# A change to a kernel

A Trainium2 kernel in raw Bass. Each change is traced through the code before it is run; then its result is given, and at the end why.

## The inputs

From the reference program:

~~~python
kernel_name = 'mk_lm_tower_d1_tok_ids512_r4_940e83'
~~~

The reference program's inputs, by name, type and shape:

~~~text
x: int32 [2, 2048]
L0_tok_embed_table: float32 [8000, 128]
L0_tok_conv_w: float32 [128, 3]
L0_tok_gamma: float32 [128]
L0_tok_beta: float32 [128]
L0_attn_ln1_w: float32 [128]
L0_attn_ln1_b: float32 [128]
L0_attn_in_proj_w: float32 [4, 512, 128]
L0_attn_conv_w: float32 [4, 256, 4]
L0_attn_conv_b: float32 [4, 256]
L0_attn_x_proj_w: float32 [4, 40, 256]
L0_attn_dt_proj_w: float32 [4, 256, 8]
L0_attn_dt_proj_b: float32 [4, 256]
L0_attn_A_log: float32 [4, 256, 16]
L0_attn_D_param: float32 [4, 256]
L0_attn_out_proj_w: float32 [4, 128, 256]
L0_attn_block_norm_w: float32 [4, 128]
L0_attn_norm_f_w: float32 [128]
L0_attn_ln2_w: float32 [128]
L0_attn_ln2_b: float32 [128]
L0_attn_fc1_w: float32 [512, 128]
L0_attn_fc1_b: float32 [512]
L0_attn_fc2_w: float32 [128, 512]
L0_attn_fc2_b: float32 [128]
L0_ffn_Wr: float32 [128, 8]
L0_ffn_br: float32 [8]
L0_ffn_W1: float32 [8, 128, 512]
L0_ffn_b1: float32 [8, 512]
L0_ffn_W2: float32 [8, 512, 128]
L0_ffn_b2: float32 [8, 128]
~~~

## The kernel

This version passes the check below. Parts that the changes do not touch are left out, as marked.

~~~python
from contextlib import ExitStack
import concourse.bass as bass
import numpy as np
from concourse import mybir
F32 = mybir.dt.float32
BF16 = mybir.dt.bfloat16
U32 = mybir.dt.uint32
ALU = mybir.AluOpType
ACT = mybir.ActivationFunctionType
AX = mybir.AxisListType.X
ds = bass.ds
P = 128
TC = 512
BATCH = 2
TOK = 4096
NCH = TOK // TC
CPB = NCH // BATCH
TT = TC // P
NL = 4
HV = 2
NS = 16
KC = 4
KT = 3
R = 8
DI = HV * P
UN = HV * NS
ITEMS = NL * NCH
E = 8
HB = 4
EPS = 1e-5
SMALL = 2.0 ** -12
SQRT_HALF = 0.5 ** 0.5
LOG_EXP = "natural_log_exp_and_others"
VEC = {}
# ... lines 35 to 41 stand in the diff
NVEC = _at
CON = {}
_at = 0
for _name, _n in (("ident", P), ("mean", P), ("center", P), ("pick", 2 * NS), ("keep", ITEMS), ("eps", 1), ("one", 1),
                  ("rank", E)):
# ... lines 47 to 52 stand in the diff
NB = 4
LEAD_B, LEAD_A, LAG = 3, 3, 4
CF = 11
FILLS = {0: [("C", 11), ("C", 12)], 1: [("C", 13)], 2: [("C", 14)], 3: [("C", 15)], 6: [("z", 0)], 7: [("z", 1)],
         10: [("x", 0)], 13: [("x", 1)], 16: [("xd", 0)], 18: [("dt", 0)], 25: [("dt", 1)], 28: [("stat", 0)]}
for _n in range(CF):
# ... lines 59 to 64 left out
FIRST_AT = {use: k for k, use in enumerate(FIRST_USES)}
LAST_AT = {use: k for k, use in enumerate([use for use in BANK_USES if use[0] == "C" and use[1] >= CF])}
def rounds(eng, one_round):
    one_round(0)
    with eng.Fori(1, CPB) as k:
# ... lines 70 to 76 stand in the diff
            return ctx.enter_context(nc.sbuf_tensor(name, shape, dt))
        def sem(name):
            return ctx.enter_context(nc.semaphore(name))
        psum = ctx.enter_context(nc.psum_tensor("banks", [P, 8, TC], F32))
        def bank(b):
# ... lines 82 to 87 stand in the diff
        r = sb("r", [P, NCH, TC])
        ident = Cn[:, CON["ident"]:CON["ident"] + P]
        meanw = Cn[:, CON["mean"]:CON["mean"] + P]
        center = Cn[:, CON["center"]:CON["center"] + P]
        eps = Cn[:, CON["eps"]:CON["eps"] + 1]
        one = Cn[:, CON["one"]:CON["one"] + 1]
        def v(name, k=0):
            return V[:, VEC[name] + k:VEC[name] + k + 1]
        h_ring = sb("h_ring", [P, NS, TC])
        c_all = sb("c_all", [P, NS, TC])
        decay = sb("decay", [P, ND, TC])
        prod = sb("prod", [P, NP, TC])
        delta = sb("delta", [P, 2, HV, TC])
        du = sb("du", [P, 2, HV, TC])
        xs = sb("xs", [P, 2, HV, TC])
        zs = sb("zs", [P, 2, HV, TC])
# ... lines 104 to 118 left out
        lg = sb("lg", [P, HV, TC])
# ... lines 120 to 149 left out
        with nc.Block() as block:
            @block.sync
            def _(sp):
                sp.dma_start(V[:, :], vec).then_inc(loaded, 16)
                sp.dma_start(Cn[:, :], con).then_inc(loaded, 16)
                sp.dma_start(idx[:, :], tok).then_inc(w_in, 16)
                sp.dma_start(wx_all, win_x).then_inc(folded, 16)
                sp.dma_start(cw_all, conv_w.partition_broadcast(P)).then_inc(folded, 16)
                for l in range(NL):
                    sp.wait_ge(w_zero, l + 1)
                    sp.dma_start(wf[:, W_Z:W_Z + DI], win_z[:, l, :]).then_inc(w_out, 16)
                    for h in range(HV):
                        for rep in range(3):
                            sp.dma_start(wf[:, W_X + h * P + 32 * rep:W_X + h * P + 32 * rep + 32],
                                         xproj[l, :, h, R:R + 2 * NS]).then_inc(w_out, 16)
                        sp.dma_start(wf[:, W_X + h * P + 96:W_X + h * P + 96 + R], xproj[l, :, h, 0:R]).then_inc(w_out, 16)
                    sp.dma_start(wf[96:96 + R, W_DT:W_DT + DI], dtw[l, :, :]).then_inc(w_out, 16)
                    sp.wait_ge(w_out, (11 * l + 10) * 16)
                    sp.wait_ge(picked, l + 2)
                    sp.dma_start(w_d[l, :, :], wf[:, :]).then_inc(w_out, 16)
                    sp.wait_ge(w_out, (11 * l + 11) * 16)
                    sp.sem_inc(neg_a, 1)
                def one_round(k):
                    for s in range(2):
                        sp.wait_ge(q0["h0_made"][s], k + 1)
                        sp.dma_start(h0_d[k + s * CPB, :, :], s_h0[s])\
                          .then_inc(q0["h0_kept"][s], 16)
                        sp.wait_ge(q0["scl"][s], 3 * k + 2)
                        sp.dma_start(s_d[k + s * CPB, :, :], s_s[s])\
                          .then_inc(q0["s_kept"][s], 16)
                rounds(sp, one_round)
                for s in range(2):
                    sp.wait_ge(q0["h0_kept"][s], 16 * CPB)
                    sp.wait_ge(q0["s_kept"][s], 16 * CPB)
            @block.gpsimd
            def _(pool):
                pool.memset(hn[:, :], 0.0)
                pool.memset(h_init[:, :, :], 0.0)
                pool.wait_ge(w_in, 16)
                for k in range(CPB):
                    for s in range(2):
                        if k:
                            pool.wait_ge(q0["turned"][s], k)
                        for t in range(TT):
                            col = (k + s * CPB) * TT + t
                            pool.indirect_dma_start(
                                out=g_tok[:, s, t * P:(t + 1) * P], out_offset=None, in_=embed,
                                in_offset=bass.IndirectOffsetOnAxis(ap=idx[:, col:col + 1], axis=0))\
                                .then_inc(gathered[s], 16)
            @block.tensor
            def _(pe):
                pe.wait_ge(loaded, 32)
                def one_round(k):
                    for s in range(2):
                        pe.wait_ge(gathered[s], (k + 1) * 16 * TT)
                        for t in range(TT):
                            last = pe.transpose(bank(4 * s)[:, t * P:(t + 1) * P], g_tok[:, s, t * P:(t + 1) * P], ident)
                        last.then_inc(q0["turned"][s], 1)
                    for m, (src, ready, count) in enumerate(((ta, "tap2", k + 1), (s_h0, "h0_made", k + 1),
                                                             (s_s, "scl", 3 * k + 2)), 1):
                        for s in range(2):
                            pe.wait_ge(q0[ready][s], count)
                            pe.matmul(bank(4 * s + 1), center, src[s], start=True, stop=True)\
                              .then_inc(q0["cen"][s], 1)
                        for s in range(2):
                            pe.wait_ge(q0["sqd"][s], 3 * k + m)
                            pe.matmul(bank(4 * s + 2), meanw, s_sq[s], start=True, stop=True)\
                              .then_inc(q0["var"][s], 1)
                rounds(pe, one_round)
            @block.scalar
            def _(act):
# ... lines 221 to 252 left out
            def _(dve):
# ... lines 254 to 261 left out
                for l in range(NL):
                    if l:
                        dve.wait_ge(neg_a, l)
                    src = wx_all[:, l, :].unsqueeze(1).to_broadcast([P, KC, DI])
# ... lines 266 to 320 left out
        chosen = sem("chosen")
# ... lines 322 to 330 left out
        kept = sem("kept")
# ... lines 332 to 354 left out
        Y, BB = (0, 1), (2, 3, 4, 5)
        with nc.Block() as block:
            @block.sync
            def _(sp):
                def load(j):
                    l = j // NCH
                    if not isinstance(j, int) or j > 0:
                        sp.wait_ge(bank_full, fill(j - 2, ("dt", 1)) + 1)
                    src = w_d[l, :, :]
                    sp.dma_start(wf[:, :], src).then_inc(front_in, 16)
                def load_out(j):
                    l = j // NCH
                    if not isinstance(j, int) or j > 0:
                        sp.wait_ge(o_full, j)
                    src = outw[l, :, :]
                    sp.dma_start(wo[:, :, :].rearrange("p h n -> p (h n)"), src).then_inc(out_in, 16)
                load(0)
                load_out(0)
                load(1)
                with sp.Fori(1, ITEMS - 1) as j:
                    load(j + 1)
                    load_out(j)
                load_out(ITEMS - 1)
            @block.tensor
            def _(pe):
# ... lines 380 to 408 left out
                def project(i):
                    pe.wait_ge(yz_in, 2 * i + 2)
                    pe.wait_ge(out_in, 16 * (i + 1))
                    for h in range(HV):
                        mm = pe.matmul(bank(Y[1]), wo[:, h, :], yz[:, h, :], start=(h == 0), stop=(h == HV - 1))
                    mm.then_inc(o_full, 1)
                def front(i, step):
# ... lines 416 to 428 left out
                    elif what == "x":
# ... lines 430 to 433 left out
                        mm = pe.matmul(shared(i, ("x", h)), wf[:, o:o + P], hn[:, k:k + TC],
# ... lines 435 to 437 left out
                    elif what == "xd":
# ... lines 439 to 441 left out
                        mm = pe.matmul(shared(i, ("xd", 0)), wf[:, W_X + h * P:W_X + h * P + P], par(xs, j, h),
# ... lines 443 to 491 left out
            def _(act):
# ... lines 493 to 508 left out
                def front(i, step):
# ... lines 510 to 525 left out
                    elif what == "silu":
                        for h in range(HV):
                            act.wait_ge(bank_full, fill(i, ("x", h)) + 1)
                            act.activation(par(xs, j, h), shared(i, ("x", h)), ACT.Silu,
                                           bias=col(V, VEC["conv_b"] + l * HV + h)).then_inc(xs_in, 1)
# ... lines 531 to 595 left out
            def _(dve):
# ... lines 597 to 618 left out
                def gate(i, h):
                    dve.wait_ge(prod_used, UN * i + NS * (h + 1))
                    dve.scalar_tensor_tensor(yt[:, :], par(xs, i, h), col(V, VEC["D"] + (i // NCH) * HV + h),
                                             bank(Y[h]), ALU.mult, ALU.add).then_inc(yt_in, 1)
# ... lines 623 to 629 left out
                def front(i, step, h=0):
                    j = i + 1
                    l = j // NCH
                    if step == "hn":
# ... lines 634 to 639 left out
                        dve.scalar_tensor_tensor(hn[:, KC - 1:KC - 1 + TC], chunk(j), col(V, VEC["block_norm"] + l),
                                                 rstd[:, :], ALU.mult, ALU.mult).then_inc(hn_in, 1)
# ... lines 642 to 644 left out
                    elif step == "rest":
                        dve.wait_ge(part_in, 3 * j + 1)
                        dve.tensor_tensor(rest[:, :], xd[0:96, :], par_s(j, 0, 96), ALU.subtract).then_inc(part_in, 1)
# ... lines 648 to 655 left out
                    elif step == "plus":
                        dve.wait_ge(exp_in, HV * j + h + 1)
                        dve.tensor_scalar(w1p[:, h, :], ea[:, h, :], 1.0, None, ALU.add).then_inc(plus_in, 1)
# ... lines 659 to 662 left out
                    elif step == "diff":
                        dve.wait_ge(base_in, HV * j + h + 1)
                        dve.tensor_tensor(lg[:, h, :], lg[:, h, :], w1p[:, h, :], ALU.subtract).then_inc(diff_in, 1)
                    elif step == "choose":
                        dve.wait_ge(diff_in, HV * j + h + 1)
                        dve.scalar_tensor_tensor(lg[:, h, :], ea[:, h, :], SMALL, lg[:, h, :], ALU.is_ge, ALU.mult)\
                           .then_inc(chosen, 1)
                    elif step == "delta":
                        dve.wait_ge(chosen, HV * j + h + 1)
                        dve.tensor_tensor(par(delta, j, h), lg[:, h, :], small_pos[:, h, :], ALU.add)\
                           .then_inc(delta_in, 1)
                    elif step == "du":
                        dve.wait_ge(delta_in, HV * j + h + 1)
                        dve.tensor_tensor(par(du, j, h), par(delta, j, h), par(xs, j, h), ALU.mult).then_inc(du_in, 1)
# ... lines 677 to 715 left out
            def _(pool):
                def weigh(i, u):
# ... lines 718 to 723 left out
                    pool.tensor_tensor(prod[:, u % NP, :], h_ring[:, n, :], c_all[:, n, :], ALU.mult).then_inc(prod_in, 1)
                def front(i, step, h):
# ... lines 726 to 733 left out
                    elif step == "base":
                        pool.wait_ge(err_in, HV * j + h + 1)
                        pool.tensor_tensor(w1p[:, h, :], w1p[:, h, :], small[:, h, :], ALU.add).then_inc(base_in, 1)
# ... lines 737 to 741 left out
                        if not last and u in FRONT:
                            front(i, *FRONT[u])
                for slot in sorted(FRONT):
                    front(-1, *FRONT[slot])
                body(0, False)
# ... lines 747 to 769 stand in the diff
    sqb = [du[:, s, 0, :] for s in range(2)]
    lnb = [du[:, s, 1, :] for s in range(2)]
    rsb = [xs[:, s, 0, :] for s in range(2)]
    tmp = [xs[:, s, 1, :] for s in range(2)]
# ... lines 774 to 789 stand in the diff
    def chunk(k, s):
        return r[:, k + s * CPB, :]
    with nc.Block() as block:
        @block.sync
        def _(sp):
            sp.dma_start(fc1_s, fc1).then_inc(w_loaded, 16)
# ... lines 796 to 822 stand in the diff
                        pe.wait_ge(q[ready][s], k + 1 if count is None else count)
                        f(s)
                each("sqd", lambda s: pe.matmul(bank(4 * s + 2), meanw, sqb[s], start=True, stop=True)
                     .then_inc(q["var"][s], 1), 3 * k + 1)
                each("hsum", lambda s: pe.matmul(bank(4 * s + 1), center, hsum[s], start=True, stop=True)
# ... lines 828 to 830 left out
                for s in range(2):
                    pe.wait_ge(q["xn"][s], k + 1)
                    for b in range(HB):
                        if b >= 2:
                            pe.wait_ge(q["g_in"][s], HB * k + b - 1)
                        pe.matmul(bank(4 * s + (0, 3)[b % 2]), fc1_s[:, b * P:(b + 1) * P], tmp[s], start=True,
                                  stop=True).then_inc(q["mlp1"][s], 1)
                for s in range(2):
                    for b in range(HB):
                        pe.wait_ge(q["g_in"][s], HB * k + b + 1)
                        mm = pe.matmul(bank(4 * s + 2), fc2_s[:, b, :], gel[s][:, b, :], start=(b == 0),
                                       stop=(b == HB - 1))
                    mm.then_inc(q["mlp2"][s], 1)
                each("h1", lambda s: pe.matmul(bank(4 * s + 1), center, h1[s], start=True, stop=True)
                     .then_inc(q["cen"][s], 1))
                each("sqd", lambda s: pe.matmul(bank(4 * s + 2), meanw, sqb[s], start=True, stop=True)
                     .then_inc(q["var"][s], 1), 3 * k + 3)
                for s in range(2):
                    pe.wait_ge(q["scl"][s], 2 * k + 2)
                    for t in range(TT):
                        mm = pe.matmul(bank(4 * s)[:, t * E:(t + 1) * E], xn[s][:, t * P:(t + 1) * P], wr_s,
# ... lines 852 to 899 stand in the diff
            def one_round(k):
                act.preload_act_table_set(LOG_EXP)
                def rs(m, s):
                    act.wait_ge(q["var"][s], 3 * k + m + 1)
                    act.activation(lnb[s], bank(4 * s + 2), ACT.Ln, bias=eps).then_inc(q["logd"][s], 1)
                    act.wait_ge(q["logd"][s], 3 * k + m + 1)
                    act.activation(rsb[s], lnb[s], ACT.Exp, scale=-0.5).then_inc(q["rst"][s], 1)
                def square(m, s):
# ... lines 908 to 915 stand in the diff
                for s in range(2):
                    square(1, s)
                for s in range(2):
                    rs(1, s)
                for s in range(2):
                    act.wait_ge(q["scl"][s], 2 * k + 1)
                    act.activation(tmp[s], xn[s], ACT.Identity, scale=v("ln2_w"), bias=v("ln2_b"))\
                       .then_inc(q["xn"][s], 1)
                for s in range(2):
                    for b in range(HB):
                        act.wait_ge(q["mlp1"][s], HB * k + b + 1)
                        act.activation(gel[s][:, b, :], bank(4 * s + (0, 3)[b % 2]), ACT.Gelu_apprx_tanh,
                                       bias=v("fc1_b", b)).then_inc(q["g_in"][s], 1)
                act.preload_act_table_set(LOG_EXP)
                for s in range(2):
                    square(2, s)
# ... lines 932 to 952 stand in the diff
                        f(s)
                def hidden(s):
                    dve.wait_ge(q["rst"][s], 3 * k + 1)
                    dve.scalar_tensor_tensor(tmp[s], chunk(k, s), v("norm_f"), rsb[s], ALU.mult, ALU.mult)\
                       .then_inc(q["hid"][s], 1)
                def hsums(s):
                    dve.wait_ge(q["hid"][s], k + 1)
                    dve.wait_ge(q["s_in"][s], 16 * (k + 1))
                    dve.tensor_tensor(hsum[s], tmp[s], s_in[s], ALU.add).then_inc(q["hsum"][s], 1)
                def scaled(m, dst):
                    def f(s):
                        dve.wait_ge(q["rst"][s], 3 * k + m + 1)
                        dve.tensor_tensor(dst[s], bank(4 * s + 1), rsb[s], ALU.mult).then_inc(q["scl"][s], 1)
# ... lines 966 to 970 left out
                def h1s(s):
                    dve.wait_ge(q["a1"][s], k + 1)
                    dve.wait_ge(q["h0_in"][s], 16 * (k + 1))
                    dve.tensor_tensor(h1[s], hsum[s], h0_in[s], ALU.add).then_inc(q["h1"][s], 1)
                each(hidden)
                each(hsums)
                each(scaled(1, xn))
# ... lines 978 to 1018 stand in the diff
    a = {k: np.asarray(x) for k, x in inputs.items()}
    def cols(x):
        return x.reshape(-1, P).T
    pre = "L0_attn_"
    vec = np.concatenate([
# ... lines 1024 to 1030 stand in the diff
    con[:, CON["mean"]:CON["mean"] + P] = 1.0 / P
    con[:, CON["center"]:CON["center"] + P] = np.eye(P) - 1.0 / P
    con[:, CON["pick"]:CON["pick"] + 2 * NS] = np.arange(P)[:, None] % (2 * NS) == np.arange(2 * NS)[None, :]
    con[:, CON["keep"]:CON["keep"] + ITEMS] = np.arange(ITEMS)[None, :] % CPB != 0
# ... lines 1035 to 1046 stand in the diff
        "xproj": a[pre + "x_proj_w"].reshape(NL, R + 2 * NS, HV, P).transpose(0, 3, 2, 1),
        "dtw": a[pre + "dt_proj_w"].transpose(0, 2, 1),
        "outw": a[pre + "out_proj_w"].reshape(NL, P, HV, P).transpose(0, 3, 2, 1).reshape(NL, P, HV * P),
        "fc1": a[pre + "fc1_w"].T,
# ... lines 1051 to 1059 stand in the diff
    args = [nc.dram_tensor(k, x.shape, mybir.dt.from_np(x.dtype), kind="ExternalInput").ap() for k, x in arrays.items()]
    args.append(nc.dram_tensor("out_0", (NCH, TT, P, P), F32, kind="ExternalOutput").ap())
    lm_tower(nc, *args)
    res = _run(nc, [arrays], core_ids=[0])
    return res.results[0]["out_0"].reshape(BATCH, TOK // BATCH, P)
~~~

## The check

Each version is built for the chip and then run in the instruction-level simulator with its race detector on. The run must end, and the outputs must be finite and agree with the reference within bounds. A version can fail by a data race, a semaphore race, a deadlock, NaN or inf, wrong values, a read of memory that it has not written, or a refusal by the build. The simulator fills memory that was never written with NaN and refuses most reads of bytes that still belong to an earlier tile. The race detector takes semaphore waits and drains, with what follows from them, as order. Queue order serves between TensorE's matmuls and transposes, except in the row-tile case below; on another engine it does not order a compute instruction's write after an earlier compute instruction's read, whatever the distance. It also counts as data races, when nothing orders them, two engines on one PSUM bank and 32-partition quadrant, reads included; two matmuls from different row tiles of one tiling mode into one bank and quadrant; and two Pool instructions in which different Q7 cores both read or both write the same 16 partitions, the cores being counted from each operand's start partition. A wait on an engine's compute instruction covers its earlier compute instructions. Most reads of SBUF or PSUM bytes last written under another tensor's name are refused, padding included.

## Change 1, to the kernel above

~~~diff
--- before.py
+++ after.py
@@ -35,7 +35,7 @@
 _at = 0
 for _name, _n in (("tok_w", KT), ("tok_gamma", 1), ("tok_beta", 1), ("ln1_w", 1), ("ln1_b", 1), ("norm_f", 1),
                   ("ln2_w", 1), ("ln2_b", 1), ("fc2_b", 1), ("block_norm", NL), ("fc1_b", HB),
-                  ("conv_b", NL * HV), ("dt_b", NL * HV), ("D", NL * HV), ("b1", E * HB),
+                  ("conv_b", NL * HV), ("dt_b", NL * HV), ("D", NL * HV),
                   ("A", NL * HV * NS)):
     VEC[_name] = _at
     _at += _n
@@ -47,6 +47,16 @@
     CON[_name] = _at
     _at += _n
 NCON = _at
+ET = 256
+NT = TOK // ET + E - 1
+RT = TOK // P
+NX = 2 * HB * P + HB + P
+SORT = {}
+_at = 0
+for _name, _n in (("ones", P), ("before", P), ("multiple", TOK // ET), ("number", NT), ("row", 1), ("restart", E * RT)):
+    SORT[_name] = _at
+    _at += _n
+NSORT = _at
 W_TAP, W_Z, W_X, W_DT = 0, KC * DI, KC * DI + DI, KC * DI + 2 * DI
 NW = W_DT + DI
 ND, NP = 4, 8
@@ -70,7 +80,7 @@
         one_round(k)
 def later(k):
     return not isinstance(k, int) or k > 0
-def lm_tower(nc, tok, embed, vec, con, win_x, win_z, conv_w, xproj, dtw, outw, fc1, fc2, wr, br, w1, w2, b2, out):
+def lm_tower(nc, tok, embed, vec, con, sort, win_x, win_z, conv_w, xproj, dtw, outw, fc1, fc2, wr, br, wexp, out):
     ctx = ExitStack()
     with ctx:
         def sb(name, shape, dt=F32):
@@ -82,6 +92,8 @@
             return psum[:, b, :]
         h0_d = nc.dram_tensor("h0_scratch", [NCH, P, TC], F32, kind="Internal").ap()
         s_d = nc.dram_tensor("s_scratch", [NCH, P, TC], F32, kind="Internal").ap()
+        x_d = nc.dram_tensor("sorted_scratch", [NT * ET, P], F32, kind="Internal").ap()
+        y_d = nc.dram_tensor("results_scratch", [NT * ET, P], F32, kind="Internal").ap()
         w_d = nc.dram_tensor("front_scratch", [NL, P, NW], F32, kind="Internal").ap()
         V = sb("V", [P, NVEC])
         Cn = sb("Cn", [P, NCON])
@@ -747,23 +759,22 @@
                 with pool.Fori(1, ITEMS - 1) as i:
                     body(i, False)
                 body(ITEMS - 1, True)
-        tail(nc, ctx, sem, bank, v, V, Cn, r, ident, meanw, center, eps, h0_d, s_d, fc1, fc2, wr, br, w1, w2, b2, out,
+        tail(nc, ctx, sem, bank, v, V, Cn, r, ident, meanw, center, eps, h0_d, s_d, x_d, y_d, sort, fc1, fc2, wr, br, wexp, out,
              h_ring, c_all, decay, prod, delta, du, xs, zs, sb)
-def tail(nc, ctx, sem, bank, v, V, Cn, r, ident, meanw, center, eps, h0_d, s_d, fc1, fc2, wr, br, w1, w2, b2, out,
+def tail(nc, ctx, sem, bank, v, V, Cn, r, ident, meanw, center, eps, h0_d, s_d, x_d, y_d, sort, fc1, fc2, wr, br, wexp, out,
          h_ring, c_all, decay, prod, delta, du, xs, zs, sb):
     names = ["s_in", "h0_in", "sqd", "var", "rst", "logd", "cen", "scl", "hid", "hsum", "mlp1", "g_in", "mlp2", "a1", "h1",
-             "xn", "out_kept", "rt", "lgt", "mx", "eq", "rk", "rm", "oh", "oht", "ohs", "b2f", "acc0", "th1",
-             "res", "up", "rl", "dn", "wt", "ac"]
+             "xn", "rt", "route", "turned", "flat"]
     q = {n: [sem(f"t_{n}_s{s}") for s in range(2)] for n in names}
     w_loaded = sem("t_w_loaded")
-    flat = c_all[:, :, :].rearrange("p a b -> p (a b)")
-    w1_s = flat[:, 0:E * HB * P].rearrange("p (e n) -> p e n", e=E)
-    w2_s = flat[:, E * HB * P:2 * E * HB * P].rearrange("p (e k o) -> p e k o", e=E, k=HB)
+    zero_in = sem("zero_in")
+    zeroed = sem("zeroed")
     fc1_s = decay[:, 0, :]
     fc2_s = decay[:, 1, :].rearrange("p (k o) -> p k o", k=HB)
     wr_s = decay[:, 2, 0:E]
     br_s = decay[:, 2, E:2 * E]
-    b2_s = decay[0:E, 3, 0:P]
+    zero = decay[:, 3, 0:P]
+    So = prod[:, 2:4, :].rearrange("p a b -> p (a b)")[:, 0:NSORT]
     D = [delta[:, s, :, :] for s in range(2)]
     s_in = [D[s][:, 0, :] for s in range(2)]
     h0_in = [D[s][:, 1, :] for s in range(2)]
@@ -774,16 +785,15 @@
     hsum = [zs[:, s, 0, :] for s in range(2)]
     xn = [zs[:, s, 1, :] for s in range(2)]
     gel = [h_ring[:, 4 * s:4 * s + 4, :] for s in range(2)]
-    hid = [h_ring[:, 8 + 4 * s:12 + 4 * s, :] for s in range(2)]
     h1 = [prod[:, s, :] for s in range(2)]
-    acc = [prod[:, 2 + s, :] for s in range(2)]
-    route = sb("route", [P, 2, 6, TT, E])
-    top = sb("top", [P, 2, 2, TT])
-    oht = sb("oht", [E, 2, TC])
+    xn_tok = c_all[:, 0:NCH, :]
+    h1_tok = c_all[:, NCH:2 * NCH, :]
+    route = sb("route", [P, 2, 3, TT, E])
+    top = sb("top", [P, 2, NCH, TT])
+    one_hot = sb("one_hot", [P, NCH, TT * E])
     lg = [route[:, s, 0] for s in range(2)]
     eq = [route[:, s, 1] for s in range(2)]
     rk = [route[:, s, 2] for s in range(2)]
-    oh = [route[:, s, 3] for s in range(2)]
     rank = Cn[:, CON["rank"]:CON["rank"] + E].unsqueeze(1).to_broadcast([P, TT, E])
     def chunk_d(t, k, s):
         return t[k + s * CPB, :, :]
@@ -796,27 +806,22 @@
             sp.dma_start(fc2_s, fc2).then_inc(w_loaded, 16)
             sp.dma_start(wr_s, wr).then_inc(w_loaded, 16)
             sp.dma_start(br_s, br.partition_broadcast(P)).then_inc(w_loaded, 16)
-            sp.dma_start(b2_s, b2).then_inc(w_loaded, 16)
-            sp.dma_start(w1_s, w1).then_inc(w_loaded, 16)
-            sp.dma_start(w2_s, w2).then_inc(w_loaded, 16)
+            sp.dma_start(So, sort).then_inc(w_loaded, 16)
+            sp.wait_ge(zero_in, 1)
+            sp.dma_start(x_d.rearrange("(p n) c -> p n c", p=P), zero.unsqueeze(1).to_broadcast([P, NT * ET // P, P]))\
+              .then_inc(zeroed, 16)
             def one_round(k):
                 for s in range(2):
                     if later(k):
                         sp.wait_ge(q["a1"][s], k)
-                    if later(k):
                         sp.wait_ge(q["h1"][s], k)
                     sp.dma_start(s_in[s], chunk_d(s_d, k, s)).then_inc(q["s_in"][s], 16)
                     sp.dma_start(h0_in[s], chunk_d(h0_d, k, s)).then_inc(q["h0_in"][s], 16)
-                for s in range(2):
-                    sp.wait_ge(q["res"][s], k + 1)
-                    sp.dma_start(out[k + s * CPB, :, :, :].rearrange("t p c -> p t c"),
-                                 acc[s].rearrange("p (t c) -> p t c", t=TT)).then_inc(q["out_kept"][s], 16)
             rounds(sp, one_round)
-            for s in range(2):
-                sp.wait_ge(q["out_kept"][s], 16 * CPB)
+            sp.wait_ge(zeroed, 16)
         @block.tensor
         def _(pe):
-            pe.wait_ge(w_loaded, 7 * 16)
+            pe.wait_ge(w_loaded, 5 * 16)
             def one_round(k):
                 def each(ready, f, count=None):
                     for s in range(2):
@@ -852,48 +857,10 @@
                                        start=True, stop=True)
                     mm.then_inc(q["rt"][s], 1)
                 for s in range(2):
-                    pe.wait_ge(q["oh"][s], k + 1)
-                    for t in range(TT):
-                        mm = pe.transpose(bank(4 * s + 1)[0:E, t * P:(t + 1) * P], oh[s][:, t, :], ident)
-                    mm.then_inc(q["oht"][s], 1)
-                for s in range(2):
-                    pe.wait_ge(q["ohs"][s], k + 1)
-                    for t in range(TT):
-                        mm = pe.matmul(bank(4 * s + 2)[:, t * P:(t + 1) * P], oht[:, s, t * P:(t + 1) * P], b2_s,
-                                       start=True, stop=True)
-                    mm.then_inc(q["b2f"][s], 1)
-                for s in range(2):
-                    pe.wait_ge(q["ohs"][s], k + 1)
-                    for t in range(TT):
-                        mm = pe.transpose(bank(4 * s + 1)[:, t * P:(t + 1) * P], h1[s][:, t * P:(t + 1) * P], ident)
-                    mm.then_inc(q["th1"][s], 1)
-                def up(s, e, b):
-                    n = e * HB + b
-                    if n >= 2:
-                        pe.wait_ge(q["rl"][s], E * HB * k + n - 1)
-                    pe.matmul(bank(4 * s + (0, 3)[n % 2]), w1_s[:, e, b * P:(b + 1) * P], xn[s], start=True,
-                              stop=True).then_inc(q["up"][s], 1)
-                def down(s, e):
-                    pe.wait_ge(q["rl"][s], E * HB * k + HB * (e + 1))
-                    if e == 0:
-                        pe.wait_ge(q["acc0"][s], k + 1)
-                    else:
-                        pe.wait_ge(q["wt"][s], E * k + e)
-                    for t in range(TT):
-                        for b in range(HB):
-                            mm = pe.matmul(bank(4 * s + 2)[:, t * P:(t + 1) * P], hid[s][:, b, t * P:(t + 1) * P],
-                                           w2_s[:, e, b, :], start=(b == 0), stop=(b == HB - 1))
-                    mm.then_inc(q["dn"][s], 1)
-                for e in range(E + 1):
-                    for s in range(2):
-                        if s == 0 and e < E:
-                            for b in range(HB):
-                                up(0, e, b)
-                        if s == 1 and e < E:
-                            for b in range(HB):
-                                up(1, e, b)
-                        if e < E:
-                            down(s, e)
+                    for src, b in ((h1, 1), (xn, 3)):
+                        for t in range(TT):
+                            mm = pe.transpose(bank(4 * s + b)[:, t * P:(t + 1) * P], src[s][:, t * P:(t + 1) * P], ident)
+                        mm.then_inc(q["turned"][s], 1)
             rounds(pe, one_round)
         @block.scalar
         def _(act):
@@ -908,8 +875,6 @@
                     act.wait_ge(q["cen"][s], 2 * k + m)
                     act.activation(sqb[s], bank(4 * s + 1), ACT.Square).then_inc(q["sqd"][s], 1)
                 for s in range(2):
-                    if later(k):
-                        act.wait_ge(q["res"][s], k)
                     act.activation(sqb[s], chunk(k, s), ACT.Square).then_inc(q["sqd"][s], 1)
                 for s in range(2):
                     rs(0, s)
@@ -932,21 +897,15 @@
                 for s in range(2):
                     rs(2, s)
                 for s in range(2):
-                    act.wait_ge(q["oht"][s], k + 1)
-                    act.activation(oht[:, s, :], bank(4 * s + 1)[0:E, :], ACT.Copy).then_inc(q["ohs"][s], 1)
-                for e in range(E):
-                    for s in range(2):
-                        for b in range(HB):
-                            n = e * HB + b
-                            act.wait_ge(q["up"][s], E * HB * k + n + 1)
-                            if b == 0 and e > 0:
-                                act.wait_ge(q["dn"][s], E * k + e)
-                            act.activation(hid[s][:, b, :], bank(4 * s + (0, 3)[n % 2]), ACT.Relu,
-                                           bias=v("b1", n)).then_inc(q["rl"][s], 1)
+                    for m, dst in enumerate((h1_tok, xn_tok)):
+                        act.wait_ge(q["turned"][s], 2 * k + m + 1)
+                        act.activation(dst[:, k + s * CPB, :], bank(4 * s + (1, 3)[m]), ACT.Identity)\
+                           .then_inc(q["flat"][s], 1)
             rounds(act, one_round)
         @block.vector
         def _(dve):
-            dve.wait_ge(w_loaded, 7 * 16)
+            dve.memset(zero, 0.0).then_inc(zero_in, 1)
+            dve.wait_ge(w_loaded, 5 * 16)
             def one_round(k):
                 def each(f):
                     for s in range(2):
@@ -978,41 +937,274 @@
                 each(a1)
                 each(h1s)
                 each(scaled(2, xn))
+                c = [k + s * CPB for s in range(2)]
                 for s in range(2):
                     dve.wait_ge(q["rt"][s], k + 1)
                     dve.tensor_tensor(lg[s], bank(4 * s)[:, 0:TT * E].rearrange("p (t e) -> p t e", t=TT),
-                                      br_s.unsqueeze(1).to_broadcast([P, TT, E]), ALU.add).then_inc(q["lgt"][s], 1)
-                    dve.wait_ge(q["lgt"][s], k + 1)
-                    dve.reduce_max(top[:, s, 0, :], lg[s], AX).then_inc(q["mx"][s], 1)
-                    dve.wait_ge(q["mx"][s], k + 1)
-                    dve.tensor_tensor(eq[s], lg[s], top[:, s, 0, :].unsqueeze(2).to_broadcast([P, TT, E]),
-                                      ALU.is_equal).then_inc(q["eq"][s], 1)
-                    dve.wait_ge(q["eq"][s], k + 1)
-                    dve.tensor_tensor(rk[s], eq[s], rank, ALU.mult).then_inc(q["rk"][s], 1)
-                    dve.wait_ge(q["rk"][s], k + 1)
-                    dve.reduce_max(top[:, s, 1, :], rk[s], AX).then_inc(q["rm"][s], 1)
-                    dve.wait_ge(q["rm"][s], k + 1)
-                    dve.tensor_tensor(oh[s], rk[s], top[:, s, 1, :].unsqueeze(2).to_broadcast([P, TT, E]),
-                                      ALU.is_equal).then_inc(q["oh"][s], 1)
-                for s in range(2):
-                    dve.wait_ge(q["b2f"][s], k + 1)
-                    if later(k):
-                        dve.wait_ge(q["out_kept"][s], 16 * k)
-                    dve.tensor_copy(acc[s], bank(4 * s + 2)).then_inc(q["acc0"][s], 1)
-                for e in range(E):
-                    for s in range(2):
-                        dve.wait_ge(q["dn"][s], E * k + e + 1)
-                        dve.tensor_tensor(tmp[s].rearrange("p (t c) -> p t c", t=TT),
-                                          bank(4 * s + 2).rearrange("p (t c) -> p t c", t=TT),
-                                          oh[s][:, :, e:e + 1].to_broadcast([P, TT, P]), ALU.mult)\
-                           .then_inc(q["wt"][s], 1)
-                        dve.wait_ge(q["wt"][s], E * k + e + 1)
-                        dve.tensor_tensor(acc[s], acc[s], tmp[s], ALU.add).then_inc(q["ac"][s], 1)
-                        dve.wait_ge(q["ac"][s], E * k + e + 1)
-                for s in range(2):
-                    dve.wait_ge(q["th1"][s], k + 1)
-                    dve.tensor_tensor(acc[s], acc[s], bank(4 * s + 1), ALU.add).then_inc(q["res"][s], 1)
+                                      br_s.unsqueeze(1).to_broadcast([P, TT, E]), ALU.add).then_inc(q["route"][s], 1)
+                for s in range(2):
+                    dve.wait_ge(q["route"][s], 6 * k + 1)
+                    dve.reduce_max(top[:, 0, c[s], :], lg[s], AX).then_inc(q["route"][s], 1)
+                for s in range(2):
+                    dve.wait_ge(q["route"][s], 6 * k + 2)
+                    dve.tensor_tensor(eq[s], lg[s], top[:, 0, c[s], :].unsqueeze(2).to_broadcast([P, TT, E]),
+                                      ALU.is_equal).then_inc(q["route"][s], 1)
+                for s in range(2):
+                    dve.wait_ge(q["route"][s], 6 * k + 3)
+                    dve.tensor_tensor(rk[s], eq[s], rank, ALU.mult).then_inc(q["route"][s], 1)
+                for s in range(2):
+                    dve.wait_ge(q["route"][s], 6 * k + 4)
+                    dve.reduce_max(top[:, 1, c[s], :], rk[s], AX).then_inc(q["route"][s], 1)
+                for s in range(2):
+                    dve.wait_ge(q["route"][s], 6 * k + 5)
+                    dve.tensor_tensor(one_hot[:, c[s], :].rearrange("p (t e) -> p t e", e=E), rk[s],
+                                      top[:, 1, c[s], :].unsqueeze(2).to_broadcast([P, TT, E]),
+                                      ALU.is_equal).then_inc(q["route"][s], 1)
             rounds(dve, one_round)
+    experts(nc, sem, sb, bank, So, ident, x_d, y_d, wexp, out, h_ring, xn_tok, h1_tok, prod, delta, du, xs, zs, top, one_hot)
+def experts(nc, sem, sb, bank, So, ident, x_d, y_d, wexp, out, h_ring, xn_tok, h1_tok, prod, delta, du, xs, zs, top, one_hot):
+    ones = So[:, SORT["ones"]:SORT["ones"] + P]
+    before = So[:, SORT["before"]:SORT["before"] + P]
+    multiple = So[:, SORT["multiple"]:SORT["multiple"] + TOK // ET]
+    number = So[:, SORT["number"]:SORT["number"] + NT]
+    row = So[:, SORT["row"]:SORT["row"] + 1]
+    restart = So[:, SORT["restart"]:SORT["restart"] + E * RT]
+    counts = prod[:, 4:6, :].rearrange("p a b -> p (a b)")[:, 0:4 * RT * E].rearrange("p (a n) -> p a n", a=4)
+    few = prod[:, 6, 0:3 * E].rearrange("p (a e) -> p a e", a=3)
+    cmp_k = prod[:, 6, 128:128 + E * (TOK // ET)].rearrange("p (e n) -> p e n", e=E)
+    cmp_t = prod[:, 6, 256:256 + NT * E].rearrange("p (t e) -> p t e", e=E)
+    tile_e = prod[:, 7, 0:3 * NT].rearrange("p (a t) -> p a t", a=3)
+    slot_f = prod[:, 7, 128:128 + RT]
+    slot = sb("slot", [P, RT], U32)
+    w_row = sb("w_row", [P, NT], U32)
+    gate = prod[:, 7, 256:256 + 4 * RT].rearrange("p (a t) -> p a t", a=4)
+    def te(t):
+        return t.rearrange("p (t e) -> p t e", e=E)
+    hr = h_ring[:, :, :].rearrange("p a b -> p (a b)")
+    w_ring = [hr[:, i * NX:(i + 1) * NX] for i in range(4)]
+    x_ring = [xs[:, i // 2, i % 2, 0:ET].rearrange("p (t c) -> p t c", c=P) for i in range(4)]
+    x_t = [zs[:, i, 0, 0:ET] for i in range(2)]
+    y_s = [zs[:, i, 1, 0:ET].rearrange("p (t c) -> p t c", c=P) for i in range(2)]
+    hid = [t[:, :, :, :].rearrange("p a b c -> p (a b c)")[:, 0:HB * ET].rearrange("p (b c) -> p b c", b=HB)
+           for t in (delta, du)]
+    back = xn_tok
+    sums = sem("sums")
+    counted = sem("counted")
+    zero_diff = sem("zero_diff")
+    gate_exp = sem("gate_exp")
+    gate_in = sem("gate_in")
+    slots_in = sem("slots_in")
+    rows_in = sem("rows_in")
+    scattered = sem("scattered")
+    fetched = [sem(f"fetched{i}") for i in range(4)]
+    x_in = [sem(f"e_x_in{i}") for i in range(4)]
+    turned = sem("e_turned")
+    x_ready = sem("e_x_ready")
+    up = sem("e_up")
+    relu_in = sem("e_relu")
+    down = sem("e_down")
+    y_made = sem("e_y_made")
+    y_kept = [sem(f"e_y_kept{i}") for i in range(2)]
+    taken = [sem(f"taken{c}") for c in range(NCH)]
+    mixed = sem("mixed")
+    kept = sem("out_kept")
+    def tile_rounds(eng, step):
+        for i in range(4):
+            step(0, i)
+        with eng.Fori(1, NT // 4) as k:
+            for i in range(4):
+                step(k, i)
+        for i in range(NT % 4):
+            step(NT // 4, i)
+    def tiles(t_d):
+        return t_d.rearrange("(j t p) c -> j p t c", p=P, t=ET // P)
+    def fixed(j):
+        return isinstance(j, int)
+    with nc.Block() as block:
+        @block.gpsimd
+        def _(pool):
+            def fetch(j):
+                if j >= 4:
+                    pool.wait_ge(y_made, j - 3)
+                pool.indirect_dma_start(out=w_ring[j % 4], out_offset=None, in_=wexp,
+                                        in_offset=bass.IndirectOffsetOnAxis(ap=w_row[:, j:j + 1], axis=0))\
+                    .then_inc(fetched[j % 4], 16)
+            pool.wait_ge(slots_in, 1)
+            for t in range(RT):
+                pool.indirect_dma_start(out=x_d, out_offset=bass.IndirectOffsetOnAxis(ap=slot[:, t:t + 1], axis=0),
+                                        in_=xn_tok[:, t // TT, (t % TT) * P:(t % TT + 1) * P], in_offset=None)\
+                    .then_inc(scattered, 16)
+                if t == RT // 2:
+                    pool.wait_ge(rows_in, 1)
+                    for j in range(4):
+                        fetch(j)
+            for j in range(4, NT):
+                fetch(j)
+            pool.wait_ge(scattered, 16 * RT)
+            pool.wait_ge(y_kept[0], 16 * ((NT + 1) // 2))
+            pool.wait_ge(y_kept[1], 16 * (NT // 2))
+            for t in range(RT):
+                pool.indirect_dma_start(out=back[:, t // TT, (t % TT) * P:(t % TT + 1) * P], out_offset=None, in_=y_d,
+                                        in_offset=bass.IndirectOffsetOnAxis(ap=slot[:, t:t + 1], axis=0))\
+                    .then_inc(taken[t // TT], 16)
+        @block.sync
+        def _(sp):
+            def load(k, i):
+                j = 4 * k + i
+                sp.dma_start(x_ring[i % 4], tiles(x_d)[j, :, :, :]).then_inc(x_in[i % 4], 16)
+            def store(k, i):
+                j = 4 * k + i
+                sp.wait_ge(y_made, j + 1)
+                sp.dma_start(tiles(y_d)[j, :, :, :], y_s[i % 2])\
+                  .then_inc(y_kept[i % 2], 16)
+            sp.wait_ge(scattered, 16 * RT)
+            for j in range(3):
+                load(0, j)
+            def step(k, i):
+                j = 4 * k + i
+                if not fixed(j) or j + 3 < NT:
+                    if not fixed(j) or j > 0:
+                        sp.wait_ge(turned, j)
+                    load(k, i + 3)
+                if not fixed(j) or j > 0:
+                    store(k, i - 1)
+            tile_rounds(sp, step)
+            store(NT // 4, NT % 4 - 1)
+            for c in range(NCH):
+                sp.wait_ge(mixed, TT * (c + 1))
+                sp.dma_start(out[c, :, :, :].rearrange("t p c -> p t c"),
+                             back[:, c, :].rearrange("p (t c) -> p t c", t=TT)).then_inc(kept, 16)
+            sp.wait_ge(kept, 16 * NCH)
+        @block.tensor
+        def _(pe):
+            hot = one_hot[:, :, :].rearrange("p a b -> p (a b)")
+            pe.matmul(bank(0)[:, 0:RT * E], before, hot, start=True, stop=True)
+            pe.matmul(bank(1)[:, 0:RT * E], ones, hot, start=True, stop=True).then_inc(counted, 1)
+            def turn(k, i):
+                j = 4 * k + i
+                pe.wait_ge(x_in[i % 4], 16 * (k + i // 4 + 1))
+                if not fixed(j) or j >= 2:
+                    pe.wait_ge(x_ready, j - 1)
+                for t in range(ET // P):
+                    mm = pe.transpose(bank(i % 2)[:, t * P:(t + 1) * P], x_ring[i % 4][:, t, :], ident)
+                mm.then_inc(turned, 1)
+            def ups(k, i):
+                j = 4 * k + i
+                pe.wait_ge(fetched[i % 4], 16 * (k + i // 4 + 1))
+                pe.wait_ge(x_ready, j + 1)
+                if not fixed(j) or j >= 2:
+                    pe.wait_ge(relu_in, HB * (j - 1))
+                for b in range(HB):
+                    o = 2 + 2 * (i % 2) + b // 2
+                    mm = pe.matmul(bank(o)[:, b % 2 * ET:(b % 2 + 1) * ET], w_ring[i % 4][:, b * P:(b + 1) * P],
+                                   x_t[i % 2], start=True, stop=True)
+                    if b % 2:
+                        mm.then_inc(up, 1)
+            def downs(k, i):
+                j = 4 * k + i
+                pe.wait_ge(relu_in, HB * (j + 1))
+                if not fixed(j) or j >= 2:
+                    pe.wait_ge(y_made, j - 1)
+                for t in range(ET // P):
+                    for b in range(HB):
+                        o = HB * P + b * P
+                        mm = pe.matmul(bank(6 + i % 2)[:, t * P:(t + 1) * P], hid[i % 2][:, b, t * P:(t + 1) * P],
+                                       w_ring[i % 4][:, o:o + P], start=(b == 0), stop=(b == HB - 1))
+                mm.then_inc(down, 1)
+            pe.wait_ge(sums, 9)
+            turn(0, 0)
+            def step(k, i):
+                j = 4 * k + i
+                if not fixed(j) or j + 1 < NT:
+                    turn(k, i + 1)
+                ups(k, i)
+                if not fixed(j) or j > 0:
+                    downs(k, i - 1)
+            tile_rounds(pe, step)
+            downs(NT // 4, NT % 4 - 1)
+        @block.scalar
+        def _(act):
+            act.wait_ge(zero_diff, 1)
+            act.activation(gate[:, 1, :], gate[:, 0, :], ACT.Exp).then_inc(gate_exp, 1)
+            def step(k, i):
+                j = 4 * k + i
+                for b in range(HB):
+                    if b % 2 == 0:
+                        act.wait_ge(up, HB // 2 * j + b // 2 + 1)
+                    if b == 0 and (not fixed(j) or j >= 2):
+                        act.wait_ge(down, j - 1)
+                    o = 2 + 2 * (i % 2) + b // 2
+                    act.activation(hid[i % 2][:, b, :], bank(o)[:, b % 2 * ET:(b % 2 + 1) * ET], ACT.Relu,
+                                   bias=w_ring[i % 4][:, 2 * HB * P + b:2 * HB * P + b + 1]).then_inc(relu_in, 1)
+            tile_rounds(act, step)
+        @block.vector
+        def _(dve):
+            done = 0
+            def chain(op):
+                nonlocal done
+                op.then_inc(sums, 1)
+                done += 1
+                dve.wait_ge(sums, done)
+            dve.wait_ge(counted, 1)
+            chain(dve.tensor_copy(counts[:, 0, :].rearrange("p (e t) -> p e t", e=E),
+                                  bank(1)[:, 0:RT * E].rearrange("p (t e) -> p e t", e=E)))
+            chain(dve.tensor_tensor_scan(counts[:, 1, :], restart, counts[:, 0, :], 0.0, ALU.mult, ALU.add))
+            total = counts[:, 1, :].rearrange("p (e t) -> p e t", e=E)
+            chain(dve.tensor_tensor(cmp_k[:, :, :], total[:, :, RT - 1:RT].to_broadcast([P, E, TOK // ET]),
+                                    multiple.unsqueeze(1).to_broadcast([P, E, TOK // ET]), ALU.is_gt))
+            chain(dve.reduce_sum(few[:, 0, :], cmp_k[:, :, :], AX))
+            chain(dve.tensor_tensor_scan(few[:, 1, :], ones[:, 0:E], few[:, 0, :], 0.0, ALU.mult, ALU.add))
+            chain(dve.tensor_tensor(few[:, 2, :], few[:, 1, :], few[:, 0, :], ALU.subtract))
+            chain(dve.scalar_tensor_tensor(te(counts[:, 2, :]), few[:, 2, :].unsqueeze(1).to_broadcast([P, RT, E]),
+                                           float(ET), total.rearrange("p e t -> p t e"), ALU.mult, ALU.add))
+            chain(dve.tensor_tensor(te(counts[:, 2, :]), te(counts[:, 2, :]),
+                                    counts[:, 0, :].rearrange("p (e t) -> p t e", e=E), ALU.subtract))
+            chain(dve.tensor_tensor(counts[:, 3, :], bank(0)[:, 0:RT * E], counts[:, 2, :], ALU.add))
+            chain(dve.tensor_tensor(counts[:, 3, :], counts[:, 3, :], one_hot[:, :, :].rearrange("p a b -> p (a b)"),
+                                    ALU.mult))
+            chain(dve.reduce_sum(slot_f[:, :], te(counts[:, 3, :]), AX))
+            dve.tensor_copy(slot[:, :], slot_f[:, :]).then_inc(slots_in, 1)
+            chain(dve.tensor_tensor(cmp_t[:, :, :], number.unsqueeze(2).to_broadcast([P, NT, E]),
+                                    few[:, 1, :].unsqueeze(1).to_broadcast([P, NT, E]), ALU.is_ge))
+            chain(dve.reduce_sum(tile_e[:, 0, :], cmp_t[:, :, :], AX))
+            chain(dve.tensor_scalar(tile_e[:, 1, :], tile_e[:, 0, :], float(E - 1), float(P), ALU.min, ALU.mult))
+            chain(dve.tensor_scalar(tile_e[:, 2, :], tile_e[:, 1, :], row, None, ALU.add))
+            dve.tensor_copy(w_row[:, :], tile_e[:, 2, :]).then_inc(rows_in, 1)
+            chosen = top[:, 0, :, :].rearrange("p a b -> p (a b)")
+            dve.tensor_tensor(gate[:, 0, :], chosen, chosen, ALU.subtract).then_inc(zero_diff, 1)
+            dve.wait_ge(gate_exp, 1)
+            chain(dve.reciprocal(gate[:, 2, :], gate[:, 1, :]))
+            dve.tensor_tensor(gate[:, 3, :], gate[:, 1, :], gate[:, 2, :], ALU.mult).then_inc(gate_in, 1)
+            def rows(k, i):
+                j = 4 * k + i
+                dve.wait_ge(turned, j + 1)
+                if not fixed(j) or j >= 2:
+                    dve.wait_ge(up, HB // 2 * (j - 1))
+                dve.tensor_copy(x_t[i % 2], bank(i % 2)[:, 0:ET]).then_inc(x_ready, 1)
+            def result(k, i):
+                j = 4 * k + i
+                dve.wait_ge(down, j + 1)
+                if not fixed(j) or j >= 2:
+                    dve.wait_ge(y_kept[i % 2], 16 * (2 * k + i // 2))
+                b2 = w_ring[i % 4][:, 2 * HB * P + HB:2 * HB * P + HB + P].unsqueeze(1).to_broadcast([P, ET // P, P])
+                dve.tensor_tensor(y_s[i % 2], bank(6 + i % 2)[:, 0:ET].rearrange("p (t c) -> p t c", c=P), b2, ALU.add)\
+                   .then_inc(y_made, 1)
+            rows(0, 0)
+            def step(k, i):
+                j = 4 * k + i
+                if not fixed(j) or j + 1 < NT:
+                    rows(k, i + 1)
+                if not fixed(j) or j > 0:
+                    result(k, i - 1)
+            tile_rounds(dve, step)
+            result(NT // 4, NT % 4 - 1)
+            dve.wait_ge(gate_in, 1)
+            for t in range(RT):
+                c, o = t // TT, (t % TT) * P
+                if t % TT == 0:
+                    dve.wait_ge(taken[c], 16 * TT)
+                dve.scalar_tensor_tensor(back[:, c, o:o + P], back[:, c, o:o + P], gate[:, 3, t:t + 1],
+                                         h1_tok[:, c, o:o + P], ALU.mult, ALU.add).then_inc(mixed, 1)
 def kernel(**inputs):
     import concourse.bacc as _bacc
     from concourse.bass_utils import run_bass_kernel_spmd as _run
@@ -1024,7 +1216,7 @@
         a["L0_tok_conv_w"], cols(a["L0_tok_gamma"]), cols(a["L0_tok_beta"]), cols(a[pre + "ln1_w"]),
         cols(a[pre + "ln1_b"]), cols(a[pre + "norm_f_w"]), cols(a[pre + "ln2_w"]), cols(a[pre + "ln2_b"]),
         cols(a[pre + "fc2_b"]), cols(a[pre + "block_norm_w"]), cols(a[pre + "fc1_b"]), cols(a[pre + "conv_b"]),
-        cols(a[pre + "dt_proj_b"]), cols(a[pre + "D_param"]), cols(a["L0_ffn_b1"]),
+        cols(a[pre + "dt_proj_b"]), cols(a[pre + "D_param"]),
         a[pre + "A_log"].reshape(NL, HV, P, NS).transpose(2, 0, 1, 3).reshape(P, NL * HV * NS)], axis=1)
     con = np.zeros((P, NCON), np.float32)
     con[:, CON["ident"]:CON["ident"] + P] = np.eye(P)
@@ -1035,12 +1227,20 @@
     con[:, CON["eps"]] = EPS
     con[:, CON["one"]] = 1.0
     con[:, CON["rank"]:CON["rank"] + E] = E - np.arange(E)[None, :]
+    sort = np.zeros((P, NSORT), np.float32)
+    sort[:, SORT["ones"]:SORT["ones"] + P] = 1.0
+    sort[:, SORT["before"]:SORT["before"] + P] = np.arange(P)[:, None] < np.arange(P)[None, :]
+    sort[:, SORT["multiple"]:SORT["multiple"] + TOK // ET] = ET * np.arange(TOK // ET)[None, :]
+    sort[:, SORT["number"]:SORT["number"] + NT] = np.arange(NT)[None, :]
+    sort[:, SORT["row"]] = np.arange(P)
+    sort[:, SORT["restart"]:SORT["restart"] + E * RT] = np.arange(E * RT)[None, :] % RT != 0
     win = a[pre + "in_proj_w"].transpose(2, 0, 1)
     arrays = {
         "tok": a["x"].reshape(TOK // P, P).T.view(np.uint32) if a["x"].dtype == np.int32 else a["x"].reshape(TOK // P, P).T,
         "embed": a["L0_tok_embed_table"],
         "vec": vec,
         "con": con,
+        "sort": sort,
         "win_x": win[:, :, 0:DI],
         "win_z": win[:, :, DI:2 * DI],
         "conv_w": a[pre + "conv_w"].transpose(0, 2, 1),
@@ -1051,9 +1251,10 @@
         "fc2": a[pre + "fc2_w"].reshape(P, HB, P).transpose(2, 1, 0),
         "wr": a["L0_ffn_Wr"],
         "br": a["L0_ffn_br"],
-        "w1": a["L0_ffn_W1"].transpose(1, 0, 2),
-        "w2": a["L0_ffn_W2"].reshape(E, HB, P, P).transpose(2, 0, 1, 3),
-        "b2": a["L0_ffn_b2"],
+        "wexp": np.concatenate([
+            a["L0_ffn_W1"], a["L0_ffn_W2"].reshape(E, HB, P, P).transpose(0, 2, 1, 3).reshape(E, P, HB * P),
+            a["L0_ffn_b1"].reshape(E, HB, P).transpose(0, 2, 1),
+            np.broadcast_to(a["L0_ffn_b2"][:, None, :], (E, P, P))], axis=2).reshape(E * P, NX),
     }
     arrays = {f"in_{k}": np.ascontiguousarray(x) for k, x in arrays.items()}
     nc = _bacc.Bacc("TRN2", target_bir_lowering=False, num_devices=1)
~~~

### Trace

1. Hunks in order.
 - `VEC` loses `b1`. New constants: ET=256, NT=4096/256+7=23, RT=32, NX=1024+4+128=1156, NSORT=128+128+16+23+1+256=552.
 - `lm_tower` and `tail` take `sort` and `wexp`. DRAM scratch `x_d` and `y_d` are [5888,128].
 - `tail`: the semaphore list shrinks. `zero`=decay[3], `So`=prod[2:4]. New `xn_tok`/`h1_tok` in `c_all`, and `one_hot`; `top` is resized; `oht`, `acc`, `hid` go.
 - sp: 5 loads, a zero-fill of `x_d`, no output store.
 - PE: the dense expert loop is replaced by transposes of h1 (bank 4s+1) and xn (bank 4s+3).
 - ACT: the `res` wait goes, flatten copies arrive. DVE: routing chain on one semaphore `route`.
 - New `experts` block: sort, scatter, 23 tiles, gather, mix. The host builds `sort` and `wexp`.

2. Space. Removed per partition: `oht` 4096 B, half of `route` 768 B, `b1` 128 B. Added: `one_hot` 1024, `top` +192, `slot` 128, `w_row` 92. This is a net reduction. Semaphores: the old tail had 35*2+1=71; now 20*2+3=43, plus 34 in `experts`, so 77. The total is not printed, but growth is 6.

3. Views. `So` needs 552 of 1024 floats. `w_ring` needs 4*1156=4624 of 8192. `counts` 4*256=1024 exactly fills prod[4:6]. prod[6]: `few` 0..23, `cmp_k` 128..255, `cmp_t` 256..439. prod[7]: `tile_e` 0..68, `slot_f` 128..159, `gate` 256..383. `hid` uses 1024 of 2048. Nothing overlaps.

4. Removed waits in the tail: does round k+1 overwrite anything still being read? ACT's first Square writes `sqb`, last read by the PE var matmul; ACT waited on `var` 3k+3 in `rs(2)`. `rsb` is rewritten in `rs(0)`, last read by DVE `scaled(2)`; PE waits `scl` 2k+2 before the transposes, and ACT waits `turned` 2k+2 before leaving the round. Ordered.
 `xn` is rewritten by `scaled(1)` after `rst` 3(k+1)+2, an ACT increment behind those `turned` waits, so the PE transposes have ended. `h1` and `hsum` follow the same chain. sp keeps `a1` k and `h1` k before reloading `s_in` and `h0_in`; the `hsums` and `h1s` readers come no later than those.

5. PSUM in the tail. The transpose into 4s+1 follows PE's `scl` 2k+2 and `sqd` 3k+3, covering both readers of that bank. 4s+3 was last read by Gelu b=3, covered by `g_in` HB*k+4. ACT reads 4s+1 at `turned` 2k+1 while PE is on 4s+3: different banks. Next round, PE first waits `sqd` 3k+4, an ACT instruction after both Identity reads. Bank 4s, read by the logits add, is rewritten by mlp1 after `xn` k+2, behind DVE's next `scaled(1)`, itself later than the logits add. Closed.

6. Routing chain: six increments per round per side. The last one is not waited on within the round; the next round's wait for 6(k+1)+3 before rewriting `rk` includes it. `lg` is rewritten after the 6k+3 wait showed the compare finished. `w_loaded` counts five DMAs, and both waits say 5*16.

7. Zero-fill: DVE memset of `zero` raises `zero_in` before DVE's own load wait, so there is no cycle. The fill has 46 rows per partition and 46*128=5888. A repeated source is allowed. sp waits `zeroed` 16 before the block ends; the scatter comes in the next block.

8. Sort arithmetic. `before[k,m]=k<m` gives ranks inside a token column; `ones` gives totals. The scan with `restart` zero at t=0 yields inclusive counts per expert. `is_gt` against 256n, summed, is the ceiling of count/256. Subtractions make both prefixes exclusive. Tile total is at most 16+7=23. Slots are distinct and below 5888. Tile t's expert is the number of cumulative sums <= t, capped at 7; the row is 128e+p, matching `wexp`'s E*P rows. PE's `sums` wait: op 1 reads bank 1, op 9 (`counts[:, 3, :]` from bank 0) reads bank 0, and the wait is exactly 9. Good.

9. Tile loops: steps 0..3, Fori k=1..4 (4..19), then 20..22.
 - j=0: turn 0, turn 1, ups 0.
 - j=2: ups waits `relu_in` 4, freeing banks 2/3; rows(3) waits `up` 4, so ups 1 has left x_t[1]; downs(1) writes bank 7.
 - Middle, k=2, i=0: result(2,-1) is j=7, with `w_ring[3]`, `y_s[1]`, and `y_kept[1]` 16*(4-1)=48. Earlier odd stores 1,3,5 make 3. Correct. store(2,-1) waits `y_made` 8. Load of j+3=11 waits `turned` 8, so tile 7 has left x_ring[3].
 - Last: step(5,0) has j+3=23, no load; the tail calls use i=2, j=22.
 Each x ring slot has one DMA in flight: its next load follows `turned`, behind PE's `x_in` wait.

10. Weight ring: fetch j waits `y_made` j-3, so result j-4 is done. That needed `down`, which needed `relu_in`, so PE, ACT and DVE readers have all ended. Hid: ACT tile j waits `down` j-1. Banks 6/7: PE waits `y_made` j-1. In `downs` the second column group's start clears bank bits only after the first group has closed, so no partial sum is lost.

11. Cycle? DVE result(j-1) waits `down` j, issued after ups(j), which needs rows(j), issued by DVE a step earlier. result(j) waits for store j-2, which sp issues in step j-1 after `turned` j-1. Pool's inline fetches at t=16 wait `rows_in`, raised before DVE waits on anything downstream; ACT's Exp precedes its loop, so `gate_exp` arrives. No cycle.

12. Finish: pool waits `y_kept` 16*12 and 16*11, the counts of even and odd tiles, and `scattered` 512 before overwriting `xn_tok`. Per-chunk `taken` reaches 64. The mix uses gate = 1*(1/1) = 1 and `h1_tok`, and sp waits `mixed` 4(c+1). Layouts (row = 256j+128t+p) agree between load, result and store. W1, W2, b1, b2 offsets add up to 1156.

13. Are 32 unordered scatters into `x_d` a race? The written rows are disjoint by step 8. A detector charging each scatter with all of `x_d` would object; the Trainium skill does not say. The rule concerns the same memory, and these bytes differ.

14. Weighing: no printed line fails. The riskiest access is the overlapping scatter of rows into `x_d` then read by `load`; distinct slots and `sp.wait_ge(scattered, 16 * RT)` close it. The forecast is a pass, with leftover doubt over how indirect writes are tracked.

Verdict before the run: it passes the check (chance of passing: 83 in 100).

### Result

The version passed the check.

## Why change 1 passed

A near version failed with a data race:

~~~text
PsumBankConflict: PSUM bank conflict (core 0): Activation READ(banks) and the earlier PE WRITE(banks) both use PSUM bank 2, partitions 0-31, and nothing orders them: the earlier instruction is PE instruction #3393 and engine Activation is only synchronized with PE instructions through #3392.
Prior Instruction I-4994 :  PE Matmult out=[dt.float32@banks_set+1280:[[4096, 128], [1, 256]]] in=[dt.float32@zs_set:[[2048, 128], [1, 256]], dt.float32@h_ring_set+128:[[8192, 128], [1, 128]]] start_tensor_calc=True stop_tensor_calc=True tile_size=(128, 128) tile_position=(0, 0)  update:S[e_up]++1
[cut]
~~~

From that version to this one:

~~~diff
--- before.py
+++ after.py
@@ -1097,6 +1097,8 @@
                 for b in range(HB):
                     o = 2 + 2 * (i % 2) + b // 2
-                    pe.matmul(bank(o)[:, b % 2 * ET:(b % 2 + 1) * ET], w_ring[i % 4][:, b * P:(b + 1) * P], x_t[i % 2],
-                              start=True, stop=True).then_inc(up, 1)
+                    mm = pe.matmul(bank(o)[:, b % 2 * ET:(b % 2 + 1) * ET], w_ring[i % 4][:, b * P:(b + 1) * P],
+                                   x_t[i % 2], start=True, stop=True)
+                    if b % 2:
+                        mm.then_inc(up, 1)
             def downs(k, i):
                 j = 4 * k + i
@@ -1128,5 +1130,6 @@
                 j = 4 * k + i
                 for b in range(HB):
-                    act.wait_ge(up, HB * j + b + 1)
+                    if b % 2 == 0:
+                        act.wait_ge(up, HB // 2 * j + b // 2 + 1)
                     if b == 0 and (not fixed(j) or j >= 2):
                         act.wait_ge(down, j - 1)
@@ -1177,5 +1180,5 @@
                 dve.wait_ge(turned, j + 1)
                 if not fixed(j) or j >= 2:
-                    dve.wait_ge(up, HB * (j - 1))
+                    dve.wait_ge(up, HB // 2 * (j - 1))
                 dve.tensor_copy(x_t[i % 2], bank(i % 2)[:, 0:ET]).then_inc(x_ready, 1)
             def result(k, i):
~~~

The easiest place to break was the sharing of one PSUM bank by two up-projection blocks. With `o = 2 + 2 * (i % 2) + b // 2`, blocks b=0 and b=1 use the two 256-column halves of one bank, and b=2 and b=3 use the next bank. Here PE increments `up` only `if b % 2:`, and ACT waits `HB // 2 * j + b // 2 + 1` before the even block. For j=0 that is `up` 1 before bank 2 and `up` 2 before bank 3, so both writes to a bank have ended before its first read. PE returns to that bank only after `pe.wait_ge(relu_in, HB * (j - 1))`.

The near version incremented `up` after every matmul, and ACT waited `HB * j + b + 1`. Its message names a PE write at `banks_set+1280`. That is bank 2 (1024) plus 256, the b=1 half, with weights at `h_ring_set+128`, which is b=1 of slot 0. Activation was synchronized one PE instruction short (#3392 against #3393). The reader is not printed; it is likely the b=0 Relu.

The message shows a bank and a partition range as the unit of conflict. The PSUM page agrees: TensorE and ScalarE on one bank and quadrant collide even at disjoint columns, and on trn2 this raises `PSUM_COLLISION`.

The third hunk only rescales the DVE wait: two increments per tile make `HB // 2 * (j - 1)` cover tile j-2.

The trace in hindsight. The forecast was right, but its reasons leave out the sharpest risk. Step 9 checks that banks 2/3 are free before PE writes them again ("ups waits `relu_in` 4"). It does not check the other direction, that ACT's read of the b=0 half waits for the b=1 write. The halved `up` counts that do this went unexamined, and step 14 named the scatter into `x_d` as riskiest.

Recounted, the figures hold: 77 semaphores against 71, 1156 columns, 23 tiles, `sums` 9, `y_kept[1]` 48 at tile 7, final `y_kept` 16*12 and 16*11. Step 4's `a1` part leans on left-out lines.

The pass settles the doubt of steps 13 and 14 for the checker: the 32 unordered scatters were not charged as a race.

To carry over. When a matmul's output is packed as two column halves of one PSUM bank for another engine to read, check that the reader's first wait covers the last write into that bank, not just the write of the half it reads. Then recount every other wait on the same semaphore.
